# A change to a kernel

A Trainium2 kernel in raw Bass. Each change is traced through the code before it is run; then its result is given, and at the end why.

## The inputs

From the reference program:

~~~python
kernel_name = 'mk_prb_d1_jaxref_r4_a3a1dd'
~~~

The reference program's inputs, by name, type and shape:

~~~text
L0_attn_x: float32 [2, 2048, 256]
L0_attn_Wqk_t: float32 [256, 256]
L0_attn_Wv_t: float32 [256, 256]
L0_attn_Wo_t: float32 [256, 256]
L0_attn_tau_t: float32 [16, 1, 1]
L0_attn_Wqk_c: float32 [256, 256]
L0_attn_Wv_c: float32 [256, 256]
L0_attn_Wo_c: float32 [256, 256]
L0_attn_tau_c: float32 [8, 1, 1]
L0_attn_ln1_w: float32 [256]
L0_attn_ln1_b: float32 [256]
L0_attn_ln2_w: float32 [256]
L0_attn_ln2_b: float32 [256]
L0_attn_gamma1: float32 [256]
L0_attn_gamma2: float32 [256]
L0_ffn_router_W: float32 [256, 8]
L0_ffn_router_b: float32 [8]
L0_ffn_W1: float32 [8, 256, 1024]
L0_ffn_b1: float32 [8, 1024]
L0_ffn_W2: float32 [8, 1024, 256]
L0_ffn_b2: float32 [8, 256]
~~~

## The kernel

This version passes the check below. Parts that the changes do not touch are left out, as marked.

~~~python
from contextlib import ExitStack
import numpy as np
import concourse.bass as bass
from concourse import mybir
F32 = mybir.dt.float32
F32R = mybir.dt.float32r
I32 = mybir.dt.int32
U32 = mybir.dt.uint32
ALU = mybir.AluOpType
ACT = mybir.ActivationFunctionType
AX = mybir.AxisListType
P = 128
EPS = 1e-5
def at_least(eng, sem, value):
    if isinstance(value, int) and value <= 0:
        return
    eng.wait_ge(sem, value)
def apart(eng):
    eng.nop(nofuse=True)
def build(nc, x, Wqk_t, Wv_t, Wo_t, tau_t, Wqk_c, Wv_c, Wo_c, tau_c, ln1_w, ln1_b, ln2_w, ln2_b,
          gamma1, gamma2, router_W, router_b, W1, b1, W2, b2, out):
    NB, S, D = x.shape
    H = tau_t.shape[0]
    CH = tau_c.shape[0]
    DH = D // H
    CD = D // CH
    NE, _, F = W1.shape
    KC = D // P
    FC = F // P
    TOK = NB * S
    TILES = TOK // P
    TB = S // P
    GT = 4
    GROUPS = TILES // GT
    GN = GT * P
    GB = GROUPS // NB
    HC = P // DH
    SLOT_TILES = (TOK - NE) // P + NE
    VW = DH + 1
    NCHUNK = S // 512
    QK_SCALE = 1.0 / float(np.sqrt(DH))
    CQ_SCALE = 1.0 / float(np.sqrt(S))
    xt = x.rearrange("b (t p) d -> p (b t) d", p=P)
    outt = out.rearrange("b (t p) d -> p (b t) d", p=P)
    q_parts = nc.dram_tensor("q_parts", [2, NB * D, S], F32).ap()
    w_parts = nc.dram_tensor("w_parts", [2, NB * H, S], F32).ap()
    x_slots = nc.dram_tensor("x_slots", [SLOT_TILES * P, D], F32).ap()
    y_slots = nc.dram_tensor("y_slots", [SLOT_TILES * P, D], F32).ap()
    xn_rows = nc.dram_tensor("xn_rows", [P, TILES, D], F32).ap()
    b1_cols = nc.dram_tensor("b1_cols", [NE, P, FC], F32).ap()
    with ExitStack() as ctx:
        def sb(name, shape, dt=F32):
            return ctx.enter_context(nc.sbuf_tensor(name, shape, dt))
        def sem(name):
            return ctx.enter_context(nc.semaphore(name))
        ps = ctx.enter_context(nc.psum_tensor("ps", [P, 8, 512], F32))
# ... lines 57 to 68 stand in the diff
        wqkc = sb("wqkc", [P, KC, D])
        woc = sb("woc", [P, KC, D])
        wvcT = sb("wvcT", [P, KC, D])
        l1w = sb("l1w", [P, KC])
        l1b = sb("l1b", [P, KC])
        l2w = sb("l2w", [P, D])
        l2b = sb("l2b", [P, D])
        g1r = sb("g1r", [P, D])
        g2r = sb("g2r", [P, D])
        tau_e = sb("tau_e", [P, NB * H])
        tauc = sb("tauc", [P, KC])
        ones = sb("ones", [P, P])
        blockones = sb("blockones", [P, P])
        diag = sb("diag", [P, CD])
        gate = sb("gate", [P, TILES])
        pos_u = sb("pos_u", [P, TILES], U32)
        emap = sb("emap", [1, SLOT_TILES], I32)
        nhalf = sb("nhalf", [P, GT])
        mv1 = sb("mv1", [P, 2, GT, 2])
        mv2 = sb("mv2", [P, 2, GT, 2])
        st1 = sb("st1", [P, 2, GT, 6])
        ve1 = sb("ve1", [P, 2, GT])
        ve2 = sb("ve2", [P, 2, GT])
        rs1 = sb("rs1", [P, 2, GT])
        rs2 = sb("rs2", [P, 2, GT])
        xg = sb("xg", [P, 2, GT, D])
        mid = ctx.enter_context(ExitStack())
        stat = mid.enter_context(nc.sbuf_tensor("stat", [P, 2, S], F32R))
        mov = mid.enter_context(nc.sbuf_tensor("mov", [P, 2, S // 2], F32R))
        work = mid.enter_context(nc.sbuf_tensor("work", [P, 9952], F32))
        def views(area):
            at = [0]
            def take(shape, dt=F32):
                n = int(np.prod(shape))
                words = n if dt == F32 else n // 2
                v = area[:, at[0]:at[0] + words]
                at[0] += words
                assert at[0] <= area.shape[1], at[0]
                if dt != F32:
                    v = v.bitcast(dt)
                if len(shape) > 1:
                    names = "abcdef"[:len(shape)]
                    v = v.rearrange("p (" + " ".join(names) + ") -> p " + " ".join(names),
# ... lines 112 to 118 stand in the diff
        aT = take([2, KC, GN])
        qp = views(XN_REST)([2, 2, KC, GN])
        take = views(early[:, :])
        wqk = take([KC, D])
        wv = take([KC, D])
        wvc = take([KC, D])
        take = views(early[:, :])
        xs = take([3, D])
        b2s = take([3, D])
        take = views(work[:, :])
        Vh = take([2, TB, VW])
        lent = take([2 * 2 * GN])
        wp = views(lent)([2, 2, GN])
        take_b = views(lent)
        osb = take_b([2, 512])
        hT = take_b([FC, P])
# ... lines 135 to 141 stand in the diff
        qr = take_b([KC, GN])
        wf = take_b([GN])
        wr = take_b([GN])
        spare = take([3 * GN])
        take_b = views(spare)
        lg = take_b([TILES, NE])
        ex = take_b([TILES, NE])
        mask = take_b([TILES, NE])
        cnt = take_b([TILES, NE])
        cum = take_b([TILES, NE])
# ... lines 152 to 156 left out
        s32 = take([4, TILES])
# ... lines 158 to 166 left out
        b1T = take([NE * FC])
# ... lines 168 to 187 left out
        xn_kept = [sem("xn_kept0"), sem("xn_kept1")]
# ... lines 189 to 196 left out
        v_taken = sem("v_taken")
# ... lines 198 to 215 left out
        v_copied = sem("v_copied")
        tau_bits = tau_e[:, :].bitcast(I32)
        HALF = P // 2
        AUX = 3 * DH
# ... lines 220 to 224 left out
        def fill_stack(sp, i, hh):
            r0 = i * 2 * DH + hh * DH
            w = w_parts[:, bass.ds(i * 2 + hh, 1), :].rearrange("c h n -> (c h) n")
            for r in range(2):
                at = r * HALF
                for k, part in enumerate((0, 0, 1)):
                    sp.dma_start(stat_raw[at + k * DH:at + (k + 1) * DH, hh], q_parts[part, bass.ds(r0, DH), :]
                                 ).then_inc(stack_loaded[hh], 16)
                for k, part in enumerate((0, 1, 0)):
                    sp.dma_start(mov_raw[at + k * DH:at + (k + 1) * DH, hh].rearrange("d (k n) -> d k n", k=2),
                                 q_parts[part, bass.ds(r0, DH), :].rearrange("d (k r n) -> d r k n", r=2, k=2)[:, r]
                                 ).then_inc(stack_loaded[hh], 16)
                sp.dma_start(stat_raw[at + AUX + 2:at + AUX + 4, hh], w).then_inc(stack_loaded[hh], 16)
                sp.dma_start(mov_raw[at + AUX:at + AUX + 2, hh].rearrange("d (k n) -> d k n", k=2),
                             w.rearrange("d (k r n) -> d r k n", r=2, k=2)[:, r]).then_inc(stack_loaded[hh], 16)
        def fill_v(i, hh):
            nc.gpsimd.tensor_copy(Vh[:, hh], V[:, bass.ds(2 * i + hh, 1)].rearrange("p h m d -> p (h m) d")
                                  ).then_inc(v_copied, 1)
        N_CONST = 8 + NB
        N_LATE = 7 + CH
        with nc.Block() as block:
            @block.sync
            def _(sp):
                def load_x(G, par):
                    at_least(sp, xn_ready, G - 1)
                    sp.dma_start(xg[:, par], xt[:, bass.ds(G * GT, GT), :]).then_inc(xload[par], 16)
                def keep(G, par):
                    sp.wait_ge(xn_ready, G + 1)
                    sp.dma_start(XN[:, bass.ds(G * GT, GT), :], xng[:, par]).then_inc(xn_kept[par], 16)
                    sp.dma_start(xn_rows[:, bass.ds(G * GT, GT), :], xng[:, par]).then_inc(xn_kept[par], 16)
                def store_q(G, par):
                    b, tok = G // GB, (G % GB) * GN
                    sp.wait_ge(q_split, G + 1)
                    for part in range(2):
                        sp.dma_start(q_parts[part, bass.ds(b * D, D), bass.ds(tok, GN)]
                                     .rearrange("(c p) n -> p c n", p=P), qp[:, par, part]).then_inc(q_stored[par], 16)
                def store_w(G, par):
                    b, tok = G // GB, (G % GB) * GN
                    sp.wait_ge(w_split, G + 1)
                    for c in range(KC):
                        sp.dma_start(w_parts[:, bass.ds(b * H + c * HC, HC), bass.ds(tok, GN)].rearrange("c h n -> h c n"),
                                     wp[32 * c:32 * c + HC, par]).then_inc(w_stored[par], 16)
# ... lines 267 to 277 left out
                for b in range(NB):
                    const(tau_e[:, b * H:(b + 1) * H], tau_t.rearrange("h a b -> (h a b)").partition_broadcast(P))
# ... lines 280 to 285 left out
                sp.dma_start(b1row[0:NE * FC], b1.rearrange("e (c p) -> (e c) p", p=P)).then_inc(turned_loaded, 16)
# ... lines 287 to 311 left out
            def _(pool):
                nc.gpsimd.memset(nhalf[:, :], -0.5)
                nc.gpsimd.memset(zero, 0.0).then_inc(zero_made, 1)
                nc.gpsimd.memset(ident[:, :], 0.0)
                nc.gpsimd.memset(ones[:, :], 1.0)
                nc.gpsimd.memset(tri, 1.0)
                nc.gpsimd.memset(sel[:, 0:HC], -0.5)
                nc.gpsimd.memset(sel[:, HC:], 0.0)
                nc.gpsimd.memset(blockones[:, :], 1.0)
                nc.gpsimd.memset(V[:, :, :, DH:VW], 1.0)
                nc.gpsimd.iota(io_i[0:1], pattern=[[1, SLOT_TILES]], base=0, channel_multiplier=0).then_inc(pool_step, 1)
                pool.wait_ge(pool_step, 1)
                nc.gpsimd.affine_select(out=ident[:, :], in_=ident[:, :], compare_op=ALU.not_equal, fill=1.0,
                                        base=0, pattern=[[-1, P]], channel_multiplier=1)
                nc.gpsimd.affine_select(out=tri, in_=tri, compare_op=ALU.is_gt, fill=0.0,
                                        base=0, pattern=[[1, P]], channel_multiplier=-1)
                nc.gpsimd.affine_select(out=sel[:, 0:HC], in_=sel[:, 0:HC], compare_op=ALU.is_ge, fill=0.0,
                                        base=0, pattern=[[-DH, HC]], channel_multiplier=1)
# ... lines 330 to 334 left out
                nc.gpsimd.affine_select(out=sel[:, 0:HC], in_=sel[:, 0:HC], compare_op=ALU.is_ge, fill=0.0,
                                        base=DH - 1, pattern=[[DH, HC]], channel_multiplier=-1)
# ... lines 337 to 350 left out
                def back(G, par):
# ... lines 352 to 357 left out
                    at_least(pool, w_stored[par], 2 * 16 * (G // 2))
# ... lines 359 to 385 left out
                pool.wait_ge(v_taken, 2 * GB)
# ... lines 387 to 392 left out
            def _(dve):
                def stats_x(G, par):
# ... lines 395 to 407 left out
                    nc.vector.tensor_scalar(ve1[:, par], mv1[:, par, :, 1], EPS, None, ALU.add).then_inc(var1_ready, 1)
                def make_xn(G, par):
# ... lines 410 to 429 left out
                    nc.vector.tensor_scalar(ve2[:, par], mv2[:, par, :, 1], EPS, None, ALU.add).then_inc(var2_ready, 1)
# ... lines 431 to 463 left out
                nc.vector.tensor_tensor(lg, ps[:, 2, 0:TILES * NE].rearrange("p (t e) -> p t e", e=NE),
                                        rb.unsqueeze(1).broadcast_to([P, TILES, NE]), ALU.add).then_inc(lg_ready, 1)
# ... lines 466 to 478 left out
            def _(act):
                def take_turned(G, par, k):
                    act.wait_ge(tr_ready, 4 * G + k + 1)
                    if k == 0:
                        at_least(act, router_done, G - 1)
                    if k == 2:
                        at_least(act, v_ready, 2 * (G - 1))
                    if k < 2:
                        nc.scalar.copy(xnT[:, par, k], ps[:, k]).then_inc(tr_taken, 1)
# ... lines 488 to 490 left out
                def take_q(G, par):
                    for M in range(KC):
                        act.wait_ge(q_ready, 2 * G + M + 1)
                        if M == 0:
                            at_least(act, q_split, G)
                            at_least(act, w_ready, G)
                        nc.scalar.activation(sq[:, M], ps[:, 3 + M], ACT.Square)
                        nc.scalar.copy(qf[:, M], ps[:, 3 + M]).then_inc(q_taken, 1)
                def take_v(G, k):
                    b, m0 = G // GB, (G % GB) * GT
                    act.wait_ge(v_ready, 2 * G + k + 1)
                    nc.scalar.copy(
                        V[:, bass.ds(b * H, H), bass.ds(m0 + 2 * k, 2), 0:DH].rearrange("p h m d -> p m h d"),
                        ps[:, 5 + k].rearrange("p (m h d) -> p m h d", m=2, h=H)).then_inc(v_taken, 1)
                def take_w(G, par):
                    act.wait_ge(w_ready, G + 1)
                    at_least(act, w_split, G)
                    nc.scalar.copy(wf[0:64], ps[0:64, 7]).then_inc(w_taken, 1)
                def group(G, par, last=False):
                    take_q(G, par)
                    if not last:
# ... lines 512 to 531 left out
                nc.scalar.copy(b1T, ps[:, 0, 0:NE * FC]).then_inc(b1_copied, 1)
                nc.scalar.copy(wvcT[:, :, :], ps[:, 1].rearrange("p (a b) -> p a b", a=KC))
            @block.tensor
            def _(pe):
                def turn(G, par, k):
# ... lines 537 to 541 left out
                    at_least(pe, tr_taken, 4 * G + k - 1)
                    for t in range(GT):
                        last = nc.tensor.transpose(ps[:, k % 2, t * P:(t + 1) * P],
                                                   src[:, par, t, (k % 2) * P:(k % 2 + 1) * P], ident[:, :])
# ... lines 546 to 603 left out
                nc.tensor.transpose(ps[:, 0, 0:NE * FC], b1row[0:NE * FC], ident[0:NE * FC, 0:NE * FC])
                for d in range(KC):
                    for k in range(KC):
                        last = nc.tensor.transpose(ps[:, 1, (d * KC + k) * P:(d * KC + k + 1) * P],
                                                   wvc[:, k, d * P:(d + 1) * P], ident[:, :])
                last.then_inc(b1_turned, 1)
        take_w = views(XNW[:, :])
        w1s = take_w([3, KC, F])
        w2s = take_w([3, FC, D])
        b1s = take([3, FC])
        take_s = views(spare)
        xsT = take_s([3, KC, P])
        ysb = take_s([3, D])
        PAIRS = NB * H // 2
# ... lines 618 to 624 stand in the diff
        logits_ready = sem("logits_ready")
        probs_ready = sem("probs_ready")
        av_done = sem("av_done")
        o_cleared = sem("o_cleared")
        o_copied = sem("o_copied")
        rec_ready = sem("rec_ready")
        ring_ready = sem("ring_ready")
        ring_taken = sem("ring_taken")
        y_ready = sem("y_ready")
        y_taken = sem("y_taken")
        y_stored = [sem(f"y_stored{k}") for k in range(3)]
        scattered = sem("scattered")
        def ring_base(i, experts):
            if isinstance(i, int) and i == 0:
                return 0
# ... lines 640 to 667 stand in the diff
            return RING + (first + k) % 2
        x_again = [sem("x_again0"), sem("x_again1")]
        xn_back = sem("xn_back")
        with nc.Block() as block:
            @block.sync
            def _(sp):
                def load_stack(i, hh):
                    at_least(sp, logits_ready, 2 * (STEPS * (i - 1) + TB * (hh + 1)))
                    fill_stack(sp, i, hh)
                def load_tile(i, tt):
                    n = 3 * (i - FIRST) + tt
                    at_least(sp, y_taken, n - 2)
                    e = sp.value_load(emap[0:1, bass.ds(n, 1)], min_val=0, max_val=NE - 1)
                    def get(dst, src):
                        sp.dma_start(dst, src).then_inc(tile_loaded[tt], 16)
                    get(xs[:, tt], x_slots[bass.ds(n * P, P), :])
                    get(w1s[:, tt], W1[bass.ds(e, 1)].rearrange("e (c p) f -> p (e c) f", p=P))
                    get(b1s[:, tt], b1_cols[bass.ds(e, 1)].rearrange("e p c -> (e p) c"))
                    get(w2s[:, tt], W2[bass.ds(e, 1)].rearrange("e (c p) n -> p (e c) n", p=P))
                    get(b2s[:, tt], b2[bass.ds(e, 1), :].broadcast_to([P, D]))
# ... lines 688 to 702 left out
                for i in range(FIRST - 1):
# ... lines 704 to 707 left out
                sp.wait_ge(scattered, 16 * TILES)
# ... lines 709 to 722 left out
                for tt, groups in ((0, (0, 1, 6, 7)), (1, (2, 3)), (2, (4, 5))):
                    sp.wait_ge(y_taken, 3 * (PAIRS - 1 - FIRST) + tt + 1)
                    for G in groups:
                        at = slice(G * GT, (G + 1) * GT)
                        sp.dma_start(XN[:, at], xn_rows[:, at]).then_inc(xn_back, 16)
            @block.gpsimd
            def _(pool):
# ... lines 730 to 733 left out
                def store_y(i, tt):
                    n = 3 * (i - FIRST) + tt
                    pool.wait_ge(y_taken, n + 1)
                    pool.dma_start(y_slots[bass.ds(n * P, P), :], ysb[:, tt]).then_inc(y_stored[tt], 16)
                pool.wait_ge(routed, 1)
                pool.wait_ge(slots_zeroed, 16)
                for par in range(2):
                    pool.wait_ge(xn_kept[par], 32 * GROUPS // 2)
                for t in range(TILES):
                    if t == TILES // 2:
                        copy_v(1, 0)
                    nc.gpsimd.indirect_dma_start(x_slots, bass.IndirectOffsetOnAxis(ap=pos_u[:, t:t + 1], axis=0),
                                                 XN[:, t], None).then_inc(scattered, 16)
                copy_v(1, 1)
                for i in range(2, FIRST + 1):
                    copy_v(i, 0)
                    copy_v(i, 1)
                with pool.Fori(FIRST, PAIRS - 1) as i:
# ... lines 752 to 756 left out
                for tt in range(3):
                    store_y(PAIRS - 1, tt)
                for tt in range(3):
                    pool.wait_ge(y_stored[tt], 16 * (PAIRS - FIRST))
            @block.scalar
            def _(act):
                head_scale = act.alloc_register("head_scale")
                def body(i, route=False):
                    for s in range(STEPS):
                        g = STEPS * i + s
                        if route and s == 2:
                            act.wait_ge(logits_shifted, 1)
                            nc.scalar.activation(ex, lg, ACT.Exp).then_inc(logits_exp, 1)
                        if s % TB == 0:
                            act.reg_load(head_scale, tau_bits[0:1, bass.ds(2 * i + s // TB, 1)])
# ... lines 772 to 779 stand in the diff
                act.wait_ge(scales_made, 1)
                body(0, route=True)
                with act.Fori(1, PAIRS) as i:
                    body(i)
            @block.vector
            def _(dve):
                nc.vector.memset(ps[:, AV], 0.0).then_inc(o_cleared, 1)
                def take_o(i, hh):
                    head = 2 * i + hh
                    dve.wait_ge(av_done, TB * (head + 1))
                    nc.vector.tensor_copy(osb[:, hh], ps[:, AV]).then_inc(o_copied, 1)
                def norm(i, experts, use, hh, shift):
                    head = 2 * (i + shift) + hh
                    k = use[("o", hh, shift)]
                    t4 = ps[:, bank(i, k)].rearrange("p (k j c) -> p j k c", k=4, j=NCHUNK)
                    dve.wait_ge(ring_ready, ring_base(i, experts) + k + 1)
                    r = rec[:, hh].rearrange("p (j k) -> p j k", j=NCHUNK)
# ... lines 797 to 831 stand in the diff
                    ins.then_inc(dve_route_step, 1)
                    dve.wait_ge(dve_route_step, n[0])
                def over_experts(v):
                    return v.unsqueeze(2).broadcast_to([P, TILES, NE])
                def over_tiles(v):
                    return v.unsqueeze(1).broadcast_to([P, TILES, NE])
# ... lines 838 to 842 left out
                mark(nc.vector.tensor_reduce(sm, ex, AX.X, ALU.add))
# ... lines 844 to 849 left out
                mark(nc.vector.tensor_scalar(s8[:, 0], io_e, float(NE), None, ALU.add))
                mark(nc.vector.scalar_tensor_tensor(lg, lg, -float(NE), over_tiles(s8[:, 0]), ALU.mult, ALU.add))
# ... lines 852 to 854 left out
                mark(nc.vector.tensor_copy(cnt, ps[:, Y, TILES * NE:2 * TILES * NE].rearrange("p (t e) -> p t e", e=NE)))
                for e in range(NE):
                    last = nc.vector.tensor_tensor_scan(cum[:, :, e], ones[:, 0:TILES], cnt[:, :, e], 0.0,
                                                        ALU.mult, ALU.add)
                mark(last)
                mark(nc.vector.tensor_scalar(s8[:, 1], cum[:, TILES - 1], float(P - 1), None, ALU.add))
# ... lines 861 to 863 left out
                mark(nc.vector.tensor_tensor_scan(s8[:, 3], ones[:, 0:NE], s8[:, 2], 0.0, ALU.mult, ALU.add))
# ... lines 865 to 867 left out
                mark(nc.vector.tensor_tensor(cum, cum, over_tiles(s8[:, 5]), ALU.add))
                mark(nc.vector.tensor_tensor(cum, ps[:, Y, 0:TILES * NE].rearrange("p (t e) -> p t e", e=NE), cum, ALU.add))
                mark(nc.vector.tensor_tensor(cum, cum, mask, ALU.mult))
                mark(nc.vector.tensor_reduce(mx, cum, AX.X, ALU.add))
# ... lines 872 to 874 left out
                mark(nc.vector.tensor_reduce(ek1[0:1], ek[0:1], AX.X, ALU.add))
                mark(nc.vector.tensor_scalar(ek1[0:1], ek1[0:1], float(NE - 1), None, ALU.min))
                mark(nc.vector.tensor_copy(emap[:, :], ek1[0:1]))
                nc.vector.tensor_copy(pos_u[:, :], mx).then_inc(routed, 1)
                dve.wait_ge(late_loaded, 16 * N_LATE)
                mark(nc.vector.tensor_tensor(wo[:, :, :], wo[:, :, :],
# ... lines 881 to 892 stand in the diff
            def _(pe):
                def logits(i, s):
                    hh, m = s // TB, s % TB
                    g = STEPS * i + s
                    if m == 0:
                        pe.wait_ge(stack_loaded[hh], 16 * STACK_DMAS * (i + 1))
                    for half in range(2):
                        at_least(pe, probs_ready, 2 * g + half - 1)
                        for r in range(2):
                            rows = slice(r * HALF, r * HALF + ROWS)
                            last = nc.tensor.matmul(ps[:, 2 * half + r], stat[rows, hh, m * P:(m + 1) * P],
                                                    mov[rows, hh, half * 512:(half + 1) * 512], start=True, stop=True,
                                                    tile_position=(r * HALF, 0))
                        last.then_inc(logits_ready, 1)
                def values(i, s):
                    hh, m = s // TB, s % TB
                    g = STEPS * i + s
                    if m == 0:
                        pe.wait_ge(v_copied, 2 * i + hh + 1)
                        at_least(pe, o_copied, 2 * i + hh)
# ... lines 913 to 919 stand in the diff
                    pe.wait_ge(o_copied, 2 * (i + shift) + hh + 1)
                    for c in range(4):
# ... lines 922 to 934 stand in the diff
                            picks, n = mask.rearrange("p t e -> p (t e)"), TILES * NE
# ... lines 936 to 979 stand in the diff
        late = sb("late", [P, 15616])
        take = views(late[:, :])
        AT = take([2, KC, GN])
        a2g = take([2, GT, D])
        a2T = take([KC, TOK])
        a2s = take([2, KC, GN])
        take_m = views(XN_REST)
        gram = take_m([NB, KC, D])
        t1 = take_m([NB, KC, D])
        rr = take_m([NB, KC, D])
        mb = take_m([NB, KC, D])
        pblk = take([NB, KC, P])
        dd = take([NB, KC, CD])
        dm = take([NB, KC, CD])
        ll = take([NB, KC, CD])
        c4 = take([NB, 3, KC])
# ... lines 996 to 1035 left out
        with nc.Block() as block:
            @block.sync
            def _(sp):
                def load(G, par):
                    sp.wait_ge(x_added, G - 1)
                    sp.dma_start(xg[:, par], xt[:, bass.ds(G * GT, GT), :]).then_inc(x_again[par], 16)
                def store(G):
                    sp.wait_ge(fin_taken, 2 * G + 2)
                    sp.dma_start(outt[:, bass.ds(G * GT, GT), :], XN[:, bass.ds(G * GT, GT)]).then_inc(out_stored, 16)
# ... lines 1045 to 1051 left out
            def _(pool):
# ... lines 1053 to 1055 left out
                def add_x(G, par):
# ... lines 1057 to 1059 left out
                    nc.gpsimd.tensor_tensor(xv, xv, xg[:, par], ALU.add).then_inc(x_added, 1)
# ... lines 1061 to 1071 left out
            def _(act):
                def take_at(G, par):
                    for c in range(KC):
# ... lines 1075 to 1077 left out
                        nc.scalar.copy(AT[:, par, c], ps[:, c]).then_inc(ring3_taken, 1)
                def take_a2(G, par):
                    for c in range(KC):
                        act.wait_ge(ring3_ready, use_a2(G) + c + 1)
                        nc.scalar.copy(a2T[:, c, bass.ds(G * GN, GN)], ps[:, c]).then_inc(ring3_taken, 1)
# ... lines 1083 to 1085 left out
                def take_gram(b):
                    act.wait_ge(gram_done, GB * (b + 1))
                    bank = ps[:, 4 + b].rearrange("p (c n) -> p c n", c=KC)
                    nc.scalar.copy(gram[:, b], bank).then_inc(gram_copied, 1)
                    act.wait_ge(corner_turned, b + 1)
                    nc.scalar.copy(gram[:, b, 1, 0:P], bank[:, 1, 0:P]).then_inc(gram_copied, 1)
                def take_t(b):
                    act.wait_ge(t_ready, b + 1)
                    nc.scalar.copy(t1[:, b].rearrange("p c n -> p (c n)"), ps[:, T_BANK[b]]).then_inc(t_copied, 1)
# ... lines 1095 to 1097 left out
                def take_r(b):
                    act.wait_ge(r_ready, b + 1)
                    nc.scalar.copy(rr[:, b].rearrange("p c n -> p (c n)"), ps[:, R_BANK[b]]).then_inc(r_copied, 1)
                def stage_f(G, par):
                    at_least(act, fin_ready, 2 * (G - 1))
                    nc.scalar.copy(a2s[:, par], a2T[:, :, bass.ds(G * GN, GN)]).then_inc(staged, 1)
# ... lines 1104 to 1128 left out
            def _(dve):
# ... lines 1130 to 1141 left out
                def make_x1(G, par):
                    for k in range(2):
                        dve.wait_ge(wo_ready, 2 * G + k + 1)
                        xv = XN[:, bass.ds(G * GT + 2 * k, 2)]
                        nc.vector.tensor_tensor(xv, ps[:, 2 + k].rearrange("p (t d) -> p t d", t=2), xv,
                                                ALU.add).then_inc(x1_ready, 1)
# ... lines 1148 to 1156 left out
                    nc.vector.tensor_scalar(ve1[:, par], mv1[:, par, :, 1], EPS, None, ALU.add).then_inc(var3_ready, 1)
# ... lines 1158 to 1172 left out
                def mark(ins):
                    n[0] += 1
                    ins.then_inc(alg_step, 1)
# ... lines 1176 to 1214 left out
                def final(G, par):
                    add_expert(G, par)
                    for k in range(2):
                        dve.wait_ge(fin_ready, 2 * G + k + 1)
                        xv = XN[:, bass.ds(G * GT + 2 * k, 2)]
                        nc.vector.tensor_tensor(xv, ps[:, FIN[par] + k].rearrange("p (t d) -> p t d", t=2), xv,
                                                ALU.add).then_inc(fin_taken, 1)
# ... lines 1222 to 1237 left out
                dve.wait_ge(gathered, 16 * TILES)
# ... lines 1239 to 1249 left out
            @block.tensor
            def _(pe):
                def turn_a(G):
                    b, t0 = G // GB, (G % GB) * GT
# ... lines 1254 to 1260 stand in the diff
                    pe.wait_ge(ring3_taken, use_a(G) + 2)
                    for k in range(2):
                        at_least(pe, x1_ready, 2 * (G - 1) + k + 1)
                        for t in range(2):
# ... lines 1265 to 1269 left out
                def turn_a2(G, par):
                    pe.wait_ge(a2_ready, G + 1)
                    for c in range(KC):
                        pe.wait_ge(ring3_taken, use_a2(G) + c - 1)
                        for t in range(GT):
                            last = nc.tensor.transpose(ps[:, c, t * P:(t + 1) * P], a2g[:, par, t, c * P:(c + 1) * P],
                                                       ident[:, :])
                        last.then_inc(ring3_ready, 1)
                def gram_of(G, par):
                    pe.wait_ge(a2_ready, G + 1)
                    bank = ps[:, 4 + G // GB]
                    for t in range(GT):
                        nc.tensor.matmul(bank[:, 0:D], a2g[:, par, t, 0:P], a2g[:, par, t],
                                         start=False, stop=False, skip_group_check=True)
                        last = nc.tensor.matmul(bank[:, D + P:2 * D], a2g[:, par, t, P:D], a2g[:, par, t, P:D],
                                                start=False, stop=False, skip_group_check=True)
                    last.then_inc(gram_done, 1)
                def corner(b):
                    pe.wait_ge(gram_copied, 2 * b + 1)
                    nc.tensor.transpose(ps[:, 4 + b, D:D + P], gram[:, b, 0, P:D], ident[:, :]).then_inc(corner_turned, 1)
# ... lines 1290 to 1399 left out
~~~

## The check

Each version is built for the chip and then run in the instruction-level simulator with its race detector on. The run must end, and the outputs must be finite and agree with the reference within bounds. A version can fail by a data race, a semaphore race, a deadlock, NaN or inf, wrong values, a read of memory that it has not written, or a refusal by the build. The simulator fills memory that was never written with NaN and refuses most reads of bytes that still belong to an earlier tile. The race detector takes semaphore waits and drains, with what follows from them, as order. Queue order serves between TensorE's matmuls and transposes, except in the row-tile case below; on another engine it does not order a compute instruction's write after an earlier compute instruction's read, whatever the distance. It also counts as data races, when nothing orders them, two engines on one PSUM bank and 32-partition quadrant, reads included; two matmuls from different row tiles of one tiling mode into one bank and quadrant; and two Pool instructions in which different Q7 cores both read or both write the same 16 partitions, the cores being counted from each operand's start partition. A wait on an engine's compute instruction covers its earlier compute instructions. Most reads of SBUF or PSUM bytes last written under another tensor's name are refused, padding included.

## Change 1, to the kernel above

~~~diff
--- before.py
+++ after.py
@@ -57,12 +57,10 @@
         XNW = sb("XNW", [P, 3 * 2 * KC * F])
         XN = XNW[:, 0:TILES * D].rearrange("p (t d) -> p t d", t=TILES)
         XN_REST = XNW[:, TILES * D:]
-        Aflat = sb("A", [P, NB * H * TB * DH])
-        A_heads = Aflat[:, :].rearrange("p (b t h d) -> p b t h d", b=NB, t=TB, h=H)
-        A_rows = Aflat[:, :].rearrange("p (b t n) -> p b t n", b=NB, t=TB)
+        shared = sb("shared", [P, TILES * D])
         Vflat = sb("V", [P, NB * H * TB * VW])
         V = Vflat[:, :].rearrange("p (h m d) -> p h m d", h=NB * H, m=TB)
-        YG = Vflat[:, 0:TILES * D].rearrange("p (t d) -> p t d", t=TILES)
+        YG = shared[:, :].rearrange("p (t d) -> p t d", t=TILES)
         ident = sb("ident", [P, P])
         early = sb("early", [P, 3 * KC * D])
         wo = sb("wo", [P, KC, D])
@@ -112,7 +110,9 @@
                                     **{k: s for k, s in zip(names, shape)})
                 return v
             return take
-        take = views(Aflat[:, :])
+        DEEP = 4
+        probs = views(shared[:, :])([DEEP, S])
+        take = views(shared[:, :])
         xng = take([2, GT, D])
         zg = take([2, GT, D])
         xnT = take([2, KC, GN])
@@ -135,7 +135,6 @@
         rec = take([2, TB])
         scale = take([2])
         big = take([2 * S])
-        probs = big.rearrange("p (a b) -> p a b", a=2)
         take_b = views(big)
         qf = take_b([KC, GN])
         sq = take_b([KC, GN])
@@ -618,7 +617,7 @@
         STEPS = 2 * TB
         FIRST = PAIRS - SLOT_TILES // 3
         assert SLOT_TILES == 3 * (PAIRS - FIRST)
-        SUBS = 10
+        ROUNDS = STEPS // 2
         TILE_DMAS = 5
         AV, Y, RING = 4, 5, 6
         tile_loaded = [sem(f"tile_loaded{k}") for k in range(3)]
@@ -640,28 +639,30 @@
             if not experts:
                 return 2 * i - 1
             return 2 * FIRST - 1 + 32 * (i - FIRST)
-        def plan(i, experts):
-            steps = []
-            for s in range(STEPS):
-                uses = []
-                if experts and s < 3 * SUBS:
-                    sub = s % SUBS
-                    if sub == 0:
-                        uses += [("x", s // SUBS, 0), ("x", s // SUBS, 1)]
-                    elif sub <= FC:
-                        uses += [("h", s // SUBS, sub - 1)]
-                if s == 1 and not (isinstance(i, int) and i == 0):
-                    uses += [("o", 1, -1)]
-                if s == TB + 1:
-                    uses += [("o", 0, 0)]
-                steps.append(uses)
+        def plain_plan(i):
+            steps = [[] for _ in range(STEPS)]
+            if not (isinstance(i, int) and i == 0):
+                steps[1].append(("o", 1, -1))
+            steps[TB + 1].append(("o", 0, 0))
             return steps
+        def expert_plan():
+            rounds = [[] for _ in range(ROUNDS)]
+            for tt in range(3):
+                at = 5 * tt
+                rounds[at] += [("x", tt, 0), ("x", tt, 1)]
+                for r in range(4):
+                    rounds[at + 1 + r] += [("h", tt, 2 * r), ("h", tt, 2 * r + 1)]
+                    rounds[at + 2 + r] += [("y", tt, 2 * r), ("y", tt, 2 * r + 1)]
+            rounds[0].append(("o", 1, -1))
+            rounds[ROUNDS // 2].append(("o", 0, 0))
+            return [sorted(r, key=lambda u: "xhyo".index(u[0])) for r in rounds]
         def use_numbers(uses_by_step):
             table, k = {}, 0
             for uses in uses_by_step:
                 for u in uses:
-                    table[u] = k
-                    k += 1
+                    if u[0] != "y":
+                        table[u] = k
+                        k += 1
             return table
         def bank(i, k):
             first = 0 if isinstance(i, int) and i == 0 else 1
@@ -772,8 +773,8 @@
                         for half in range(2):
                             act.wait_ge(logits_ready, 2 * g + half + 1)
                             if half == 0:
-                                at_least(act, av_done, g - 1)
-                            nc.scalar.activation(probs[:, s % 2, half * 1024:(half + 1) * 1024],
+                                at_least(act, av_done, g - DEEP + 1)
+                            nc.scalar.activation(probs[:, s % DEEP, half * 1024:(half + 1) * 1024],
                                                  ps[:, 2 * half:2 * half + 2].rearrange("p a b -> p (a b)"),
                                                  ACT.Exp, scale=head_scale
                                                  ).then_inc(probs_ready, 1)
@@ -797,35 +798,45 @@
                     nc.vector.reciprocal(r, t4[:, :, :, DH]).then_inc(rec_ready, 1)
                     dve.wait_ge(rec_ready, head + 1)
                     nc.vector.tensor_tensor(
-                        A_heads[:, bass.ds(head // H, 1), :, bass.ds(head % H, 1)]
-                        .rearrange("p b (j k) h d -> p (b h j) k d", j=NCHUNK),
+                        V[:, bass.ds(head, 1), :, 0:DH].rearrange("p h (j k) d -> p (h j) k d", j=NCHUNK),
                         t4[:, :, :, 0:DH], r.unsqueeze(3).broadcast_to([P, NCHUNK, 4, DH]), ALU.mult
                     ).then_inc(ring_taken, 1)
-                def body(i, experts):
-                    uses = plan(i, experts)
+                def plain_body(i):
+                    uses = plain_plan(i)
                     use = use_numbers(uses)
                     for s in range(STEPS):
                         if s == 0 and not (isinstance(i, int) and i == 0):
                             take_o(i - 1, 1)
                         if s == TB:
                             take_o(i, 0)
-                        for u in uses[s]:
+                        for kind, a, b in uses[s]:
+                            norm(i, False, use, a, b)
+                def expert_body(i):
+                    rounds = expert_plan()
+                    use = use_numbers(rounds)
+                    for n in range(ROUNDS):
+                        if n == 0:
+                            take_o(i - 1, 1)
+                        if n == ROUNDS // 2:
+                            take_o(i, 0)
+                        for u in rounds[n]:
                             kind, a, b = u
-                            k = use[u]
                             if kind == "o":
-                                norm(i, experts, use, a, b)
-                                continue
-                            dve.wait_ge(ring_ready, ring_base(i, experts) + k + 1)
-                            if kind == "x":
-                                nc.vector.tensor_copy(xsT[:, a, b], ps[:, bank(i, k), 0:P]).then_inc(ring_taken, 1)
+                                norm(i, True, use, a, b)
+                            elif kind == "y":
+                                if b == FC - 1:
+                                    dve.wait_ge(y_ready, 3 * (i - FIRST) + a + 1)
+                                    at_least(dve, y_stored[a], 16 * (i - FIRST))
+                                    nc.vector.tensor_tensor(ysb[:, a], ps[:, Y, 0:D], b2s[:, a], ALU.add
+                                                            ).then_inc(y_taken, 1)
                             else:
-                                nc.vector.tensor_scalar(hT[:, b], ps[:, bank(i, k), 0:P], b1s[:, a, b:b + 1], 0.0,
-                                                        ALU.add, ALU.max).then_inc(ring_taken, 1)
-                        if experts and s < 3 * SUBS and s % SUBS == SUBS - 1:
-                            tt = s // SUBS
-                            dve.wait_ge(y_ready, 3 * (i - FIRST) + tt + 1)
-                            at_least(dve, y_stored[tt], 16 * (i - FIRST))
-                            nc.vector.tensor_tensor(ysb[:, tt], ps[:, Y, 0:D], b2s[:, tt], ALU.add).then_inc(y_taken, 1)
+                                k = use[u]
+                                dve.wait_ge(ring_ready, ring_base(i, True) + k + 1)
+                                if kind == "x":
+                                    nc.vector.tensor_copy(xsT[:, a, b], ps[:, bank(i, k), 0:P]).then_inc(ring_taken, 1)
+                                else:
+                                    nc.vector.tensor_scalar(hT[:, b], ps[:, bank(i, k), 0:P], b1s[:, a, b:b + 1], 0.0,
+                                                            ALU.add, ALU.max).then_inc(ring_taken, 1)
                 n = [0]
                 def mark(ins):
                     n[0] += 1
@@ -881,12 +892,12 @@
                                              g1r[:, :].unsqueeze(1).broadcast_to([P, KC, D]), ALU.mult))
                 mark(nc.vector.tensor_scalar(tauc[:, :], tauc[:, :], CQ_SCALE, None, ALU.mult))
                 mark(nc.vector.tensor_reduce(diag[:, :], ident[:, :].rearrange("p (a b) -> p b a", b=CD), AX.X, ALU.add))
-                body(0, False)
+                plain_body(0)
                 with dve.Fori(1, FIRST) as i:
-                    body(i, False)
-                body(FIRST, True)
+                    plain_body(i)
+                expert_body(FIRST)
                 with dve.Fori(FIRST + 1, PAIRS) as i:
-                    body(i, True)
+                    expert_body(i)
                 take_o(PAIRS - 1, 1)
                 norm(PAIRS, True, {("o", 1, -1): 0}, 1, -1)
             @block.tensor
@@ -913,7 +924,7 @@
                     pe.wait_ge(probs_ready, 2 * g + 2)
                     for j in range(NCHUNK):
                         last = nc.tensor.matmul(ps[32 * j:32 * j + VW, AV], Vh[:, hh, m],
-                                                probs[:, s % 2, j * 512:(j + 1) * 512],
+                                                probs[:, s % DEEP, j * 512:(j + 1) * 512],
                                                 start=(m == 0), stop=(m == TB - 1), tile_position=(0, 32 * j))
                     last.then_inc(av_done, 1)
                 def turn_o(i, k, hh, shift):
@@ -922,13 +933,13 @@
                         last = nc.tensor.transpose(ps[:, bank(i, k), c * P:(c + 1) * P],
                                                    osb[:, hh, c * P:(c + 1) * P], ident[:, :])
                     last.then_inc(ring_ready, 1)
-                def body(i, experts, last_one=False, route=False):
-                    uses = plan(i, experts)
+                def plain_body(i, route=False):
+                    uses = plain_plan(i)
                     use = use_numbers(uses)
                     for s in range(STEPS):
                         if s + 1 < STEPS:
                             logits(i, s + 1)
-                        elif not last_one:
+                        else:
                             logits(i + 1, 0)
                         if route and s == 10:
                             pe.wait_ge(mask_ready, 1)
@@ -936,44 +947,59 @@
                             nc.tensor.matmul(ps[:, Y, 0:n], tri, picks, start=True, stop=True)
                             nc.tensor.matmul(ps[:, Y, n:2 * n], ones[:, :], picks, start=True, stop=True
                                              ).then_inc(ranks_ready, 1)
-                        sub, tt = s % SUBS, s // SUBS
                         for u in uses[s]:
-                            kind, a, b = u
-                            k = use[u]
-                            at_least(pe, ring_taken, ring_base(i, experts) + k - 1)
-                            if kind == "o":
-                                turn_o(i, k, a, b)
-                            elif kind == "x":
-                                if b == 0:
-                                    pe.wait_ge(tile_loaded[a], 16 * TILE_DMAS * (i - FIRST + 1))
-                                nc.tensor.transpose(ps[:, bank(i, k), 0:P], xs[:, a, b * P:(b + 1) * P],
-                                                    ident[:, :]).then_inc(ring_ready, 1)
-                            else:
-                                if b == 0:
-                                    pe.wait_ge(ring_taken, ring_base(i, experts) + use[("x", a, 1)] + 1)
-                                for c in range(KC):
-                                    last = nc.tensor.matmul(ps[:, bank(i, k), 0:P], w1s[:, a, c, b * P:(b + 1) * P],
-                                                            xsT[:, a, c], start=(c == 0), stop=(c == KC - 1))
-                                last.then_inc(ring_ready, 1)
-                        if experts and tt < 3 and sub >= 2:
-                            c = sub - 2
-                            pe.wait_ge(ring_taken, ring_base(i, experts) + use[("h", tt, c)] + 1)
-                            if c == 0:
-                                at_least(pe, y_taken, 3 * (i - FIRST) + tt)
-                            ins = nc.tensor.matmul(ps[:, Y, 0:D], hT[:, c], w2s[:, tt, c],
-                                                   start=(c == 0), stop=(c == FC - 1))
-                            if c == FC - 1:
-                                ins.then_inc(y_ready, 1)
+                            at_least(pe, ring_taken, ring_base(i, False) + use[u] - 1)
+                            turn_o(i, use[u], u[1], u[2])
                         values(i, s)
+                def expert(i, u, use):
+                    kind, a, b = u
+                    if kind == "y":
+                        pe.wait_ge(ring_taken, ring_base(i, True) + use[("h", a, b)] + 1)
+                        if b == 0:
+                            at_least(pe, y_taken, 3 * (i - FIRST) + a)
+                        ins = nc.tensor.matmul(ps[:, Y, 0:D], hT[:, b], w2s[:, a, b],
+                                               start=(b == 0), stop=(b == FC - 1))
+                        if b == FC - 1:
+                            ins.then_inc(y_ready, 1)
+                        return
+                    k = use[u]
+                    at_least(pe, ring_taken, ring_base(i, True) + k - 1)
+                    if kind == "o":
+                        turn_o(i, k, a, b)
+                    elif kind == "x":
+                        if b == 0:
+                            pe.wait_ge(tile_loaded[a], 16 * TILE_DMAS * (i - FIRST + 1))
+                        nc.tensor.transpose(ps[:, bank(i, k), 0:P], xs[:, a, b * P:(b + 1) * P],
+                                            ident[:, :]).then_inc(ring_ready, 1)
+                    else:
+                        if b == 0:
+                            pe.wait_ge(ring_taken, ring_base(i, True) + use[("x", a, 1)] + 1)
+                        for c in range(KC):
+                            last = nc.tensor.matmul(ps[:, bank(i, k), 0:P], w1s[:, a, c, b * P:(b + 1) * P],
+                                                    xsT[:, a, c], start=(c == 0), stop=(c == KC - 1))
+                        last.then_inc(ring_ready, 1)
+                def expert_body(i, last_one=False):
+                    rounds = expert_plan()
+                    use = use_numbers(rounds)
+                    for n in range(ROUNDS):
+                        logits(i, 2 * n + 1)
+                        for u in rounds[n]:
+                            expert(i, u, use)
+                        if n + 1 < ROUNDS:
+                            logits(i, 2 * n + 2)
+                        elif not last_one:
+                            logits(i + 1, 0)
+                        values(i, 2 * n)
+                        values(i, 2 * n + 1)
                 logits(0, 0)
                 pe.wait_ge(o_cleared, 1)
-                body(0, False, route=True)
+                plain_body(0, route=True)
                 with pe.Fori(1, FIRST) as i:
-                    body(i, False)
-                body(FIRST, True)
+                    plain_body(i)
+                expert_body(FIRST)
                 with pe.Fori(FIRST + 1, PAIRS - 1) as i:
-                    body(i, True)
-                body(PAIRS - 1, True, True)
+                    expert_body(i)
+                expert_body(PAIRS - 1, True)
                 at_least(pe, ring_taken, ring_base(PAIRS, True) - 1)
                 turn_o(PAIRS, 0, 1, -1)
         mid.close()
@@ -1254,7 +1280,8 @@
                     for c in range(KC):
                         at_least(pe, ring3_taken, use_a(G) + c - 1)
                         for t in range(GT):
-                            last = nc.tensor.transpose(ps[:, c, t * P:(t + 1) * P], A_rows[:, b, t0 + t, c * P:(c + 1) * P],
+                            last = nc.tensor.transpose(ps[:, c, t * P:(t + 1) * P],
+                                                       V[:, b * H + c * HC:b * H + (c + 1) * HC, t0 + t, 0:DH],
                                                        ident[:, :])
                         last.then_inc(ring3_ready, 1)
                 def project(G, par):
~~~

### Trace

**Step 1. Hunks in diff order.**
- 57: `Aflat` goes, `shared` `[P, TILES*D]` arrives, and `YG` moves from `Vflat` to `shared`.
- 112: `probs` becomes `[DEEP=4, S]` in `shared`; xng, zg, xnT, aT are also views of it.
- 135: the old `probs` in `big` goes.
- 618/640: `SUBS` goes; `plan` becomes `plain_plan` and `expert_plan`, and "y" uses take no ring number.
- 772: ACT writes slot `s % 4` and waits av_done `g-3`.
- 797: the norm writes V; the DVE bodies split.
- 881: callers.
- 913 to 979: PE reads slot `s % 4`; expert rounds take two steps each.
- 1254: `turn_a` transposes a strided V view.

**Step 2. Dimensions.**
SLOT_TILES, the 32 in `ring_base` and the two 64-row halves fit D=256, KC=2, S=2048, NB=2, TB=16, DH=16, H=16, HC=8, VW=17, FC=8, NE=8. That gives TILES=32, PAIRS=16, STEPS=32, SLOT_TILES=39, FIRST=3, ROUNDS=16. `shared` holds 32*256 = 8192 words. `probs` needs 4*2048 = 8192. The early views need 2048*4 = 8192. YG needs 8192. The `assert at[0] <= area.shape[1]` holds. A had 2*16*16*16 = 8192 words too, so SBUF does not grow.

**Step 3. Does the ring numbering still total 32?**
`expert_plan` gives three tiles of 2 x and 8 h, plus 2 o, which is 32. `rounds[0]` is x00 (k=0), x01 (1), o(1,-1) (2). Round 1 has h0, h1 (3, 4). Round 2 has h2, h3, y0, y1. Round 5 has x(1,0), x(1,1), y(0,6), y(0,7). Round 15 has y(2,6), y(2,7), and `at+2+r` peaks at 15. DVE and PE share the sorted list. Base 5 at i=3 is 2*3-1, and each later trip adds 32. Use k waits ring_taken base+k-1, which says k-2 is taken, so the two-bank ring is safe. Bank parity `first + k` agrees with an odd base.

**Step 4. Is a probs slot overwritten early, or does ACT starve?**
Step g=4 writes slot 0 after av_done 1, so values(0) has read it. Steps 0 to 3 skip the wait. In an expert round n, PE issues logits 2n+1, the uses, logits 2n+2, then values 2n and 2n+1. Logits 2n+2, half 1, waits probs_ready for step 2n+1. That exp waits av_done 2n-2, while 2n values have been issued by then. For n=0 at i=3, g0=96: logits(98) needs exp 97, which needs av_done 94, met. In the last round, logits(i+1,0) needs exp 31 of i, which needs only value 27. No cycle appears there.

**Step 5. Output bank AV.**
`take_o(i, 0)` now runs at round 8 and needs av_done through step 15, issued in round 7. PE's `turn_o` in round 8 waits o_copied, then values(i,16) waits `2*i + hh` = 2i+1, which the same take supplies. At n=0, `take_o(i-1, 1)` needs the previous trip's value 31, already issued. values(i,0) waits o_copied 2i before writing AV, so there is no bank conflict. osb[hh] is rewritten only after DVE's earlier norm waited on ring_ready for its transpose.

**Step 6. hT and bank Y.**
Can h(1,0) overwrite hT[0] before y(0,0) reads it? DVE waits ring_ready of h(1,0), issued by PE in round 6, after y(0,0) in round 2. That wait covers it. h(2,0) in round 11 follows y(1,7) in round 10. y(1,0) in round 7 waits y_taken 1 (at i=3), which DVE gives in round 5 after y_ready. y(0,b) waits ring_taken of its own h. ysb waits y_stored. The first y(0,0) follows DVE's rank reads through ring_taken.

**Step 7. Do the loads still come in time?**
`load_tile` waits y_taken n-2, the same slot one trip back. The tile ends move from after logits 10, 20, 30 to after logits 11, 21, 31. All still precede logits(i+1,0) in PE order. The sync and Pool loop bodies that pair these waits with stack loads and `copy_v` are partly left out. No printed wait turns the shift into a cycle.

**Step 8. The norm into V.**
`"p h (j k) d -> p (h j) k d"`: the h step is 272 = 4*68, so the group merges even apart from its size 1. Destination, `t4[:, :, :, 0:DH]` and r broadcast are all `[P,4,4,16]`. There is one PSUM input and one SBUF input. The norm of a head overwrites what `fill_v` reads. That copy raises v_copied, PE values waits on it, av_done follows, and `take_o` precedes the norm. Other heads occupy separate 272-word runs. Column DH is untouched.

**Step 9. `turn_a`.**
The read `V[:, b*H+c*HC : ..., t0+t, 0:DH]` is `[P, 8, 16]`, steps 272 and 1, 128 elements in h-then-d order, as A_rows had. Partitions come from dim 0. PE takes later dims as element steps, so the operand is encodable. Whether the builder's `transpose` accepts a three-dimensional input is not printed. The data is written under V by DVE in the preceding block.

**Step 10. YG.**
Its old place, V, is read in the last block, which would clash; `shared` is not read there except as YG. The last probs readers are PE's values, followed by av_done, DVE's `take_o` and the block's end.

**Step 11. First probs write against the early use of `shared`.**
Slot 0 covers words 0 to 2047, which is exactly xng. `keep(7, 1)` reads xng[:,1] by DMA, counted on xn_kept. Who waits before ACT's exp of step 0? The printed waits on ACT are scales_made and logits_ready. PE's are stack_loaded. Only Pool is shown waiting `xn_kept[par], 32 * GROUPS // 2`, in this same block. In the passing code the same xng bytes received A from DVE at step 17 of pair 0, and no printed line orders that either, so an ordering line lies among those left out. If it is a wait in the first block it covers ACT too; if it is on DVE in the second block it does not. The tail of the first sync block is left out, so this stays an open exposure. zg, xnT and aT have engine users whose last accesses fall before the block boundary.

**Step 12. Column tiles and row tiles.**
Two `values` in succession write AV by column tile. Logits use banks 0 to 3, one row tile per bank. Expert products use 5 to 7. No row-tile pair meets in a bank.

**Step 13. Weighing.**
Counts, rings, depths and index maps agree. The riskiest access is ACT's first write into xng's bytes, closed only if a left-out line orders it after the last `keep` reads; a data race would be the failure. Second is the three-dimensional transpose input. No printed line establishes a fault, so the forecast is a pass.

Verdict before the run: it passes the check (chance of passing: 66 in 100).

### Result

The version was refused by the build.

~~~text
AssertionError: matmul: the stationary operand (lhsT) lowers to [[8704, 128], [272, 8], [1, 16]], which must be a [K, M] pattern with exactly one free dimension (got 3 dims including the partition dim); slice or rearrange lhsT so its free dims merge (the compiler back end: "RHS AP can only have one free dimension")
  line 1424, in kernel: build(nc, **args)
  line 1276, in build: @block.tensor
  line 1370, in _: turn_a(G)
  line 1283, in turn_a: last = nc.tensor.transpose(ps[:, c, t * P:(t + 1) * P],
~~~

## Trying a fix

The refused stationary operand is the data that `turn_a` transposes, `V[:, b * H + c * HC:b * H + (c + 1) * HC, t0 + t, 0:DH]`. In the message, 8704 = 32*272 is V's row per partition, [272, 8] the eight heads and [1, 16] the values. Sixteen values at step 1 end 256 words short of the next head, so two free dimensions remain where one is allowed. Step 9 traced this operand, called it encodable and left the builder's answer open.

Change 1 set this off by replacing `A_rows`, where heads were adjacent. A repair must give each token tile one step over heads and values. Since DH = TB = 16, storing value d of tile t at d*VW + t gives step 17, and 16*17 = 272 reaches the next head. The norm must write that order.

~~~diff
--- before.py
+++ after.py
@@ -799,5 +799,5 @@
                     dve.wait_ge(rec_ready, head + 1)
                     nc.vector.tensor_tensor(
-                        V[:, bass.ds(head, 1), :, 0:DH].rearrange("p h (j k) d -> p (h j) k d", j=NCHUNK),
+                        V[:, bass.ds(head, 1), 0:DH, 0:TB].rearrange("p h d (j k) -> p (h j) k d", j=NCHUNK),
                         t4[:, :, :, 0:DH], r.unsqueeze(3).broadcast_to([P, NCHUNK, 4, DH]), ALU.mult
                     ).then_inc(ring_taken, 1)
@@ -1282,5 +1282,6 @@
                         for t in range(GT):
                             last = nc.tensor.transpose(ps[:, c, t * P:(t + 1) * P],
-                                                       V[:, b * H + c * HC:b * H + (c + 1) * HC, t0 + t, 0:DH],
+                                                       V[:, b * H + c * HC:b * H + (c + 1) * HC, 0:DH, t0 + t]
+                                                       .rearrange("p h d -> p (h d)"),
                                                        ident[:, :])
                         last.then_inc(ring3_ready, 1)
~~~

The operand becomes [17, 128] in the same head-then-value order, and the norm still fills the same 256 words of each head, so the ordering is unchanged. The size-1 head must group with j at step 4; the old `A_heads` rearrange grouped unmergeable size-1 dimensions too. The refusal may hide the exposure of step 11: the first exp into `xng`. Later stack loads on SP likely order the earlier `keep` reads within each ring. A pass is more likely than not. Chance of passing: 74 in 100.

The patched version failed with a data race.

~~~text
RaceCondition: Single-core race (core 0)
WRITE(shared) without proper synchronization with prior op READ(shared) that updates xn_kept1 to 128, but this WRITE only waited on xn_kept1 >= 96. The prior op is SDMA packets on HWDGE queue of SP (qSPDynamicHW) engines 0,1,2,3,4,5,6,7,8,9,10,11,12,13,14,15 (#73 on engine 0).
Prior Instruction I-218 :  SP DMACopy out=[dt.float32@xn_rows_set+7168:[[8192, 128], [1, 1024]]] in=[dt.float32@shared_set+1024:[[8192, 128], [1, 1024]]] queue=qSPDynamicHW mode=Copy oob_is_err=True cce_op=AluOpType.bypass single_packet=False ant_dge_precooked=True  update:S[xn_kept1]+=16
Current Instruction I-2154 : ACT Activation wait:S[logits_ready]>=2 out=[dt.float32@shared_set+1024:[[8192, 128], [1, 1024]]] in=[dt.float32@ps_set+1024:[[4096, 128], [1, 1024]], 0, R[Activation_head_scale], 0] func=ActivationFunctionType.Exp  update:S[probs_ready]++1
~~~

### A second try, on top of the first

The first refusal is gone: the version builds, and a second fault that it hid shows, the exposure that step 11 left open. The first forecast was wrong to count on ring order.

I-218 is the second DMA of `keep(7, 1)`. It reads `xng[:, 1]`, words 1024 to 2047 of `shared`, for `xn_rows` and brings `xn_kept1` to 4*32 = 128. I-2154 is ACT's exp of step 0, half 1, into the same words of `probs` slot 0. It was ordered only after 96, the count of three groups. Change 1 caused this by placing `probs` in `shared` over `xng`.

ACT must wait for 32 * GROUPS // 2 = 128 before its first exp. Half 0 covers `xng[:, 0]` in the same way and printed lines give it no such wait, so both counters belong there; Pool's wait does not bind ACT.

~~~diff
--- before.py
+++ after.py
@@ -780,4 +780,6 @@
                                                  ).then_inc(probs_ready, 1)
                 act.wait_ge(scales_made, 1)
+                for par in range(2):
+                    act.wait_ge(xn_kept[par], 32 * GROUPS // 2)
                 body(0, route=True)
                 with act.Fori(1, PAIRS) as i:
~~~

Each counter ends at 128 from four groups of two DMAs, so the wait covers every `keep` read before any exp writes `shared`. Those DMAs belong to the first block and need nothing from the second, so no deadlock follows. Slots 1 to 3 cover `zg`, `xnT` and `aT`, whose visible users are engines ordered by the block's end. What remains is a fault later in the run, in the expert rounds or in `YG`; a pass is likelier. Chance of passing: 77 in 100.

The patched version passed the check.

The pass confirms both mends together: the transpose builds and the exp race is gone. The program was not run on a chip. No run tested the `xn_kept[0]` wait alone, and the race names only `xn_kept1`. The first forecast's "Later stack loads on SP likely order the earlier `keep` reads" was a guess about SP lines that are left out, and the race refuted it for `keep(7, 1)`: no stack load that this exp waited for ordered that read, although within one ring a later packet's write does come after an earlier packet's read. The patch cures both faults. ACT's first exp can no longer overlap the last `keep` DMAs, and V's order now needs DH = TB.

## Why change 1 failed

The deciding rule comes from the builder: outside `perf_mode=DoubleRow`, a stationary operand must lower to exactly one free dimension, after the free dims that can merge have merged. Before the change, A's order `p b t h d` put the heads of one token tile side by side, so each slice was one run.

The second fault has its own rule: a write must be ordered after every earlier DMA read of its bytes, and a wait for an earlier count of that DMA's semaphore does not by itself supply that. Before the change `probs` lay in `big`, so ACT's exps did not touch `xng`.

On a chip. The build refuses this version, so no program exists and nothing reaches a chip.

The trace in hindsight. Step 9 stood at the right place with the right numbers. It then called the operand encodable because later dims are element steps. That general SBUF rule does not show that a stationary operand may keep two free dimensions; by the message it may not, so "encodable" was false for this operand. The warning sign was printed: the diff replaced a slice that was a single run with a split one. Step 13 ranked this second and still forecast a pass.

Step 11 raised the other exposure rightly, and the race confirmed it. An ordering line that serves DVE's later write need not serve ACT's first one, so the passing kernel was no evidence for ACT. With both mended, the patched version passed, which bears out the trace's counts for the ring, the depth and the rounds.

To carry over. When a change moves a stationary operand, such as the data that a TensorE transpose reads, into a padded or reordered layout, write out the slice's step and count pairs and check that its free dimensions still merge into one, as this builder demands of the stationary operand. When it also lays a buffer over bytes that a DMA reads, find what orders the new first writer after that read; a wait for that DMA's full count, direct or through other engines, is the plain way.
